# A change to a kernel

A Trainium2 kernel in raw Bass. Each change is traced through the code before it is run; then its result is given, and at the end why.

## The inputs

From the reference program:

~~~python
kernel_name = 'mk_seq_preln_d2_jaxref_r8_0d22b3'
~~~

The reference program's inputs, by name, type and shape:

~~~text
L0_attn_x: float32 [8, 512, 128]
L0_attn_Wq: float32 [128, 128]
L0_attn_Wk: float32 [128, 128]
L0_attn_Wv: float32 [128, 128]
L0_attn_Wbeta: float32 [128, 16]
L0_attn_Wg: float32 [128, 128]
L0_attn_Wout: float32 [128, 128]
L0_attn_ln_g: float32 [128]
L0_attn_ln_b: float32 [128]
L0_ffn_rw1: float32 [128, 512]
L0_ffn_rb1: float32 [512]
L0_ffn_rw2: float32 [512, 8]
L0_ffn_rb2: float32 [8]
L0_ffn_ew1: float32 [8, 128, 512]
L0_ffn_eb1: float32 [8, 512]
L0_ffn_ew2: float32 [8, 512, 128]
L0_ffn_eb2: float32 [8, 128]
L1_attn_ln_w: float32 [128]
L1_attn_ln_b: float32 [128]
L1_attn_Wq: float32 [128, 64]
L1_attn_Wk: float32 [128, 64]
L1_attn_Wv: float32 [128, 128]
L1_attn_gk_w1: float32 [128, 16]
L1_attn_gk_w2: float32 [16, 64]
L1_attn_gk_b2: float32 [64]
L1_attn_Wg: float32 [128, 128]
L1_attn_rms_w: float32 [8]
L1_attn_Wo: float32 [128, 128]
L1_attn_W1: float32 [128, 256]
L1_attn_b1: float32 [256]
L1_attn_W2: float32 [256, 128]
L1_attn_b2: float32 [128]
L1_ffn_router_w: float32 [128, 16]
L1_ffn_router_b: float32 [16]
L1_ffn_w1: float32 [16, 128, 256]
L1_ffn_b1: float32 [16, 256]
L1_ffn_w2: float32 [16, 256, 128]
L1_ffn_b2: float32 [16, 128]
~~~

## The kernel

This version passes the check below. Parts that the changes do not touch are left out, as marked.

~~~python
import concourse.bass as bass
from concourse import mybir
from contextlib import ExitStack
class Steps:
    def __init__(self, eng, sem):
        self.eng, self.sem, self.count = eng, sem, 0
    def done(self, ins):
        ins.then_inc(self.sem, 1)
        self.count += 1
        self.eng.wait_ge(self.sem, self.count)
def build(nc, I, out):
    f32, f16, i32, u32 = mybir.dt.float32, mybir.dt.float16, mybir.dt.int32, mybir.dt.uint32
# ... lines 13 to 15 left out
    MUL, ADD, SUB, MAX = ALU.mult, ALU.add, ALU.subtract, ALU.max
    B, T, C = I["L0_attn_x"].shape
    NT = T // 128
    TILES = B * NT
    H = 16
    D = C // H
    DK = 4
    E0, CAP, HC0 = 8, 512, 4
# ... lines 24 to 29 stand in the diff
        def sb(name, shape, dt=f32):
            return ctx.enter_context(nc.sbuf_tensor(name, shape, dt))
        def sem(name):
            return ctx.enter_context(nc.semaphore(name))
        resid = sb("resid", [128, TILES, C])
        A = [sb(f"A{n}", [128, B * T]) for n in range(1, 8)]
        A1, A2, A3, A4, A5, A6, A7 = A
        scratch = sb("scratch", [128, 11 * 1024])
        def carve(k, n=1):
            return scratch[:, k * 1024:(k + n) * 1024]
        ident = sb("ident", [128, 128])
# ... lines 41 to 53 left out
        cols = sb("cols", [128, 76])
        brow = sb("brow", [1, 152])
        bcast = sb("bcast", [128, 152])
        LNG, LNB, RB1, EB1, LNW1, LNB1, AB1, MB1, GKB, RMSW = 0, 1, 2, 6, 38, 39, 40, 42, 74, 75
        w_q, w_k, w_v, w_g, w_o = (sb(n, [128, 128]) for n in ("w_q", "w_k", "w_v", "w_g", "w_o"))
        w_b = sb("w_b", [128, H])
        w_brep = sb("w_brep", [128, 128])
# ... lines 61 to 64 left out
        u_v, u_g, u_o = (sb(n, [128, 128]) for n in ("u_v", "u_g", "u_o"))
        u_qrep, u_krep = sb("u_qrep", [128, DK, 128]), sb("u_krep", [128, DK, 128])
        u_gk1, u_gk2 = sb("u_gk1", [128, 16]), sb("u_gk2", [16, 64])
        u_1, u_2 = sb("u_1", [128, 256]), sb("u_2", [128, 2, C])
        u_r = sb("u_r", [128, E1])
        mb2 = sb("mb2", [E1, C])
# ... lines 71 to 76 left out
        coef1 = sb("coef", [128, TILES, E1])
        coef0 = coef1[:, :, 0:E0]
        PS = ctx.enter_context(nc.psum_tensor("PS", [128, 8, 512], f32))
        def bank(n, k=1):
            return PS[:, n, :] if k == 1 else PS[:, n:n + k, :]
        HEAD = 4
# ... lines 83 to 99 stand in the diff
                   "m0_cT_mm", "m0_hid_mm", "m0_out_mm", "m0_bias_mm", "m1_cT_mm", "m1_hid_mm", "m1_out_mm", "m1_bias_mm",
                   "tr7", "v_mm7", "g_mm7", "g1_mm", "gk_mm", "r1_k", "r1_e", "r1_q", "r1_acc",
                   "rms_mm", "rms_spread", "proj_o1", "tr11", "hid11_mm", "mlp_mm", "tr12", "lg12_mm"],
        }
        signals = {n: sem(n) for v in SIGNALS.values() for n in v}
        def S(name):
            return signals[name]
        def start_signals(eng, who):
            for n in SIGNALS[who]:
                eng.sem_inc(S(n), HEAD)
        stage_done, s_x, s_w, s_wm0, s_wm1, s_out = (
# ... lines 111 to 118 left out
        s_pool = sem("pool_steps0")
        s_var, s_std = sem("token_variances"), sem("token_deviations")
# ... lines 121 to 126 stand in the diff
        o0 = A1
        xT0 = A2
        e0w1 = A6[:, :].rearrange("p (e h) -> p e h", e=E0)
        e0w2 = A7[:, :].rearrange("p (e i c) -> p e i c", e=E0, c=C)
        z = A1[:, :].rearrange("p (n c) -> p n c", c=C)
        hT1, v1, sg1 = A2, A3, A4
# ... lines 133 to 141 stand in the diff
        def pair(k):
            return carve(k).rearrange("p (j t) -> p j t", j=2)
# ... lines 144 to 153 left out
        sq = halves(5)
        sqk = halves(6)
# ... lines 156 to 165 stand in the diff
        idx = carve(10)[:, 256:512].bitcast(u32).rearrange("p (n e) -> p n e", e=8)
        idf = carve(10)[:, 512:640].rearrange("p (n e) -> p n e", e=4)
        oh0, oh1, picked, place = (carve(8)[:, k * 256:(k + 1) * 256].rearrange("p (n e) -> p n e", e=E0)
# ... lines 169 to 172 left out
        def _(sp):
            xv = I["L0_attn_x"].rearrange("b (n p) c -> b p n c", p=128)
            for b in range(B):
                sp.dma_start(resid[:, b * NT:(b + 1) * NT, :], xv[b]).then_inc(s_x, 16)
            count = 0
            def load(dst, src):
                nonlocal count
                sp.dma_start(dst, src).then_inc(s_w, 16)
# ... lines 181 to 217 left out
            load(mb2[:, :], I["L1_ffn_b2"])
            assert count == W_LOADS
            sp.wait_ge(stage_done, 4 * 4)
# ... lines 221 to 228 stand in the diff
                sp.dma_start(ov[b], resid[:, b * NT:(b + 1) * NT, :]).then_inc(s_out, 16)
            sp.wait_ge(s_out, 16 * B)
        @block.gpsimd
        def _(pool):
# ... lines 233 to 277 left out
                pool.tensor_tensor(bk0[:, c], k0[:, c], bk0[:, c], MUL).then_inc(S("bk_ready"), 1)
# ... lines 279 to 284 left out
            def additions(pre, v, pairs):
                for b in range(B):
                    for p in range(pairs):
# ... lines 288 to 290 left out
                        pool.tensor_tensor(cbuf[p % 2], cs[p % 2],
                                           v[:, bts(b, T)].unsqueeze(1).to_broadcast([128, 2, T]),
                                           MUL).then_inc(S(pre + "c"), 1)
            additions("r0_", v0, D // 2)
            stage_end(pool, 3)
            for b in range(B):
                u = b % 2
                pool.wait_ge(S("y_ready"), at(b))
                pool.wait_ge(S("proj_o"), at(b, 2))
                pool.tensor_tensor(yg[u], y[u], sg0[:, bts(b, T)], MUL).then_inc(S("yg_ready"), 1)
# ... lines 301 to 308 stand in the diff
            A_ = nc.scalar.activation
            def norm_std(n):
                act.wait_ge(s_var, n + 1)
                A_(rstd[:, :], var[:, :], ACT.Sqrt, bias=epsc[:, 0:1]).then_inc(s_std, 1)
            start_signals(act, "act")
            act.wait_ge(s_const, 1)
            act.wait_ge(s_colsT, 1)
            A_(cols[:, :], bank(0)[:, 0:76], ACT.Copy)
# ... lines 317 to 338 stand in the diff
                A_(sq[b % 2], q0[:, bts(b, T)], ACT.Square)
                A_(sqk[b % 2], k0[:, bts(b, T)], ACT.Square).then_inc(S("sq_k"), 1)
# ... lines 341 to 343 left out
            for b in range(B):
                c = bts(b, T)
                act.wait_ge(S("q_norm"), at(b))
                A_(q_hl[:, 0, c], q0[:, c], ACT.Copy).then_inc(S("q_high"), 1)
                act.wait_ge(S("bk_ready"), at(b))
                A_(bk_hl[:, 0, c], bk0[:, c], ACT.Copy).then_inc(S("bk_high"), 1)
            stage_end(act, 2)
            def outputs(pre, dst, b, u, pairs):
                act.wait_ge(S(pre + "acc"), at(b * pairs + pairs - 1))
                A_(dst[:, bts(b, T)], bank(6 + u), ACT.Copy).then_inc(S(pre + "o"), 1)
# ... lines 354 to 381 left out
            with act.Fori(0, B // 2) as i:
                for u in range(2):
# ... lines 384 to 387 left out
                    for h in range(HC0):
                        act.wait_ge(S("hid5_mm"), at(b * HC0 + h))
                        A_(hid[u][:, h, :], bank(2 + h), ACT.Relu,
                           bias=cols[:, RB1 + h:RB1 + h + 1]).then_inc(S("hid5"), 1)
# ... lines 392 to 394 left out
            def experts(pre, E, HC, coef, func, bias0):
                with act.Fori(0, B) as b:
                    act.wait_ge(S(pre + "cT_mm"), at(b, 1))
                    A_(cstage[:, :, 0:E], coef[:, bts(b, NT), :], ACT.Copy).then_inc(S(pre + "cs"), 1)
                    act.wait_ge(S(pre + "cT_mm"), at(b))
                    act.wait_ge(S(pre + "bias_mm"), at(b, 1))
                    A_(cT[0:E, :], bank(6)[0:E, :], ACT.Copy).then_inc(S(pre + "cT"), 1)
                    for e in range(E):
                        n = b * E + e
                        act.wait_ge(S(pre + "out_mm"), at(n, 2))
                        for h in range(HC):
                            act.wait_ge(S(pre + "hid_mm"), at(n * HC + h))
                            A_(hid[e % 2][:, h, :], bank((e * HC + h) % 4), func,
                               bias=cols[:, bias0 + e * HC + h:bias0 + e * HC + h + 1]).then_inc(S(pre + "hid"), 1)
            experts("m0_", E0, HC0, coef0, ACT.Relu, EB1)
# ... lines 410 to 431 stand in the diff
            st.done(A_(gb, ga, ACT.Exp, scale=-1.0))
            A_(ga, gb, ACT.Ln, bias=1.0).then_inc(s_ln, 1)
            act.wait_ge(s_log, 1)
            st.done(A_(gate, gb, ACT.Exp, scale=1.0 / GATE_NORM))
            A_(gate_hl[:, 0, :], gate, ACT.Copy).then_inc(s_high, 1)
            stage_end(act, 8)
            def keys(b, u, first):
                for p in range(DK // 2):
                    n = b * (DK // 2) + p
                    act.wait_ge(S("r1_k"), at(n))
                    act.wait_ge(S("r1_c"), at(n, 2))
                    A_(cs[p % 2], bank(0, 2), ACT.Copy).then_inc(S("r1_coef"), 1)
# ... lines 444 to 452 left out
            for b in range(B):
                act.wait_ge(S("rms_mm"), at(b, 2))
                A_(sq[b % 2], o1[:, bts(b, T)], ACT.Square).then_inc(S("o1_sq"), 1)
            act.wait_ge(S("rms_mm"), at(B - 1))
# ... lines 457 to 488 stand in the diff
            V = nc.vector
            TT, TS, STT = V.tensor_tensor, V.tensor_scalar, V.scalar_tensor_tensor
            def tile_stats(src, b):
                for t in range(NT):
                    last = V.bn_stats(stats[:, b * NT + t, :], src[:, b * NT + t, :])
                return last
            def norm_scalars(st, n):
# ... lines 496 to 501 left out
                STT(out=var[:, :], in0=var[:, :], scalar=1.0 / C, in1=tmpb[:, :], op0=MUL, op1=ADD).then_inc(s_var, 1)
                dve.wait_ge(s_std, n + 1)
                st.done(V.reciprocal(rstd[:, :], rstd[:, :]))
            def normalise(dst, src, b):
                for t in range(NT):
                    g = b * NT + t
                    last = TS(dst(t), src[:, g, :], mean[:, bass.ds(g, 1)], rstd[:, bass.ds(g, 1)], SUB, MUL)
                return last
# ... lines 510 to 512 left out
            with dve.Fori(0, B) as b:
                tile_stats(resid, b).then_inc(S("stats0"), 1)
# ... lines 515 to 520 left out
            for k in range(DK):
                V.tensor_copy(u_krep[:, k, :].rearrange("p (h i) -> p h i", i=D),
                              u_k[:, :].rearrange("p (h k) -> p k h", k=DK)[:, k, :].unsqueeze(2).to_broadcast([128, H, D]))
                TS(u_qrep[:, k, :].rearrange("p (h i) -> p h i", i=D),
# ... lines 525 to 540 stand in the diff
                half = slice(512 * s, 512 * s + 512)
                st.done(TS(nrm[:, half], nrm[:, half], 1e-12, None, MAX))
                V.reciprocal(rn[:, half], nrm[:, half]).then_inc(s_rn, 1)
            for b in range(B):
                c = bts(b, T)
                dve.wait_ge(S("rk_mm"), at(b))
                TT(k0[:, c], k0[:, c], bank(4 + b % 2), MUL).then_inc(S("bk_in"), 1)
                dve.wait_ge(S("rq_mm"), at(b))
                TT(q0[:, c], q0[:, c], bank(2 + b % 2), MUL).then_inc(S("q_norm"), 1)
            stage_end(dve, 2)
            def beta_kk(b, p):
# ... lines 552 to 554 left out
                TT(kk[p % 2], cs[p % 2], k0[:, bts(b, T)].unsqueeze(1).to_broadcast([128, 2, T]),
                   MUL).then_inc(S("r0_kk"), 1)
# ... lines 557 to 585 left out
            def add_projection(b, dst, proj, added, stat):
                u = b % 2
                dve.wait_ge(S(proj), at(b))
                xs = dst[:, b * NT:(b + 1) * NT, :]
# ... lines 590 to 647 left out
            def combine(pre, E, coef, final):
                with dve.Fori(0, B) as b:
                    xs = resid[:, bts(b, NT), :]
                    dve.wait_ge(S(pre + "bias_mm"), at(b))
                    TT(xs, xs, bank(7).rearrange("p (n c) -> p n c", c=C), ADD).then_inc(S(pre + "bias"), 1)
                    dve.wait_ge(S(pre + "bias"), at(b))
                    for e in range(E):
                        n = b * E + e
                        dve.wait_ge(S(pre + "out_mm"), at(n))
                        for t in range(NT):
                            g = b * NT + t
                            last = STT(out=resid[:, g, :], in0=bank(4 + e % 2)[:, t * C:(t + 1) * C],
                                       scalar=coef[:, g, e:e + 1], in1=resid[:, g, :], op0=MUL, op1=ADD)
                        last.then_inc(S(pre + "acc"), 1)
                        dve.wait_ge(S(pre + "acc"), at(n))
                    if not final:
                        tile_stats(resid, b).then_inc(S(pre + "stats"), 1)
# ... lines 665 to 668 left out
            with dve.Fori(0, B) as b:
                normalise(lambda t: z[:, b * NT + t, :], resid, b).then_inc(S("z_ready"), 1)
                dve.wait_ge(S("z_ready"), at(b))
# ... lines 672 to 687 stand in the diff
            TT(gb, gm, ga, SUB).then_inc(s_log, 1)
            dve.wait_ge(s_high, 1)
            TT(gate_hl[:, 1, :], gate, gate_hl[:, 0, :], SUB)
# ... lines 691 to 699 left out
            V.reciprocal(rn[:, 0:512], nrm[:, 0:512]).then_inc(s_rmsr, 1)
            for b in range(B):
                u = b % 2
                dve.wait_ge(S("rms_spread"), at(b))
                TT(y[u], o1[:, bts(b, T)], bank(3 + u), MUL).then_inc(S("y1_raw"), 1)
                dve.wait_ge(S("y1_raw"), at(b))
                dve.wait_ge(S("proj_o1"), at(b, 2))
                STT(out=yg[u], in0=y[u], scalar=cols[:, RMSW:RMSW + 1], in1=sg1[:, bts(b, T)],
                    op0=MUL, op1=MUL).then_inc(S("yg1_ready"), 1)
                if b >= 1:
                    add_projection(b - 1, z, "proj_o1", "z_added", "stats10")
            add_projection(B - 1, z, "proj_o1", "z_added", "stats10")
# ... lines 712 to 742 stand in the diff
            dve.wait_ge(s_exp12, 1)
            st.done(V.tensor_reduce(out=tmpa[:, :], in_=coef1[:, :, :], axis=AX, op=ADD))
            st.done(V.reciprocal(tmpa[:, :], tmpa[:, :]))
# ... lines 746 to 756 left out
            for k in range(TOP1):
                st.done(one_hot(oh, k, E1))
                if k == 0:
                    st.done(TT(coef1[:, :, :], oh, over(top[:, :, k], E1), MUL))
# ... lines 761 to 768 stand in the diff
            def mm(o, l, r, start=True, stop=True):
                return nc.tensor.matmul(o, l, r, start=start, stop=stop)
            def tile(v, t):
                return v[:, t * 128:(t + 1) * 128]
            def transposes(dst, src):
                for t in range(NT):
                    last = nc.tensor.transpose(tile(dst, t), src[:, t, :], ident[:, :])
                return last
            def tokens_out(dst, act_T, w):
                for t in range(NT):
                    last = mm(tile(dst, t), tile(act_T, t), w)
                return last
            start_signals(pe, "pe")
            pe.wait_ge(s_const, 1)
            pe.wait_ge(s_w, 16 * W_LOADS)
# ... lines 784 to 806 stand in the diff
                pe.wait_ge(S("sq_k"), at(b))
                mm(bank(0), window, sq[b % 2], start=b == 0, stop=b == B - 1)
                mm(bank(1), window, sqk[b % 2], start=b == 0, stop=b == B - 1).then_inc(S("ss_k"), 1)
            pe.wait_ge(s_rn, 2)
            for b in range(B):
                pe.wait_ge(S("bk_in"), at(b, 2))
                mm(bank(4 + b % 2), expand[:, b, :], rn[:, 512:1024]).then_inc(S("rk_mm"), 1)
                pe.wait_ge(S("q_norm"), at(b, 2))
                mm(bank(2 + b % 2), expand[:, b, :], rn[:, 0:512]).then_inc(S("rq_mm"), 1)
# ... lines 816 to 903 left out
            def experts(pre, E, HC, x_T, w1, w2, b2):
                with pe.Fori(0, B) as b:
                    def hidden(e):
                        for h in range(HC):
                            n = (b * E + e) * HC + h
                            pe.wait_ge(S(pre + "hid"), at(n, 4))
                            mm(bank((e * HC + h) % 4), w1[:, e, h * 128:(h + 1) * 128],
                               x_T[:, bts(b, T)]).then_inc(S(pre + "hid_mm"), 1)
                    def outputs(e):
                        n = b * E + e
                        pe.wait_ge(S(pre + "hid"), at(n * HC + HC - 1))
                        pe.wait_ge(S(pre + "acc"), at(n, 2))
                        for t in range(NT):
                            for h in range(HC):
                                last = mm(tile(bank(4 + e % 2), t), tile(hid[e % 2][:, h, :], t), w2[:, e, h, :],
                                          start=h == 0, stop=h == HC - 1)
                        last.then_inc(S(pre + "out_mm"), 1)
                    pe.wait_ge(S(pre + "cs"), at(b))
                    pe.wait_ge(S(pre + "cT"), at(b, 1))
                    for t in range(NT):
                        last = nc.tensor.transpose(tile(bank(6)[0:E, :], t), cstage[:, t, 0:E], ident[:, :])
                    last.then_inc(S(pre + "cT_mm"), 1)
                    hidden(0)
                    pe.wait_ge(S(pre + "cT"), at(b))
                    pe.wait_ge(S(pre + "bias"), at(b, 1))
                    tokens_out(bank(7), cT[0:E, :], b2[:, :]).then_inc(S(pre + "bias_mm"), 1)
                    for e in range(E):
                        if e < E - 1:
                            hidden(e + 1)
                        outputs(e)
# ... lines 934 to 956 stand in the diff
                P = DK // 2
                for p in range(P):
# ... lines 959 to 964 left out
                    picked_pair(2, lambda j: pickg[:, u, 2 * p + j, :], gate_hl, half).then_inc(S("r1_e"), 1)
# ... lines 966 to 985 left out
            def project1(b):
# ... lines 987 to 989 left out
                tokens_out(bank(5 + u), yg[u], u_o[:, :]).then_inc(S("proj_o1"), 1)
            for b in range(B):
                pe.wait_ge(S("y1_raw"), at(b, 2))
                mm(bank(3 + b % 2), expand[:, b, :], rn[:, 0:512]).then_inc(S("rms_spread"), 1)
                if b:
# ... lines 995 to 1032 stand in the diff
        "L0_attn_ln_g", "L0_attn_ln_b", "L0_ffn_rw1", "L0_ffn_rb1", "L0_ffn_rw2", "L0_ffn_rb2", "L0_ffn_ew1",
        "L0_ffn_eb1", "L0_ffn_ew2", "L0_ffn_eb2", "L1_attn_ln_w", "L1_attn_ln_b", "L1_attn_Wq", "L1_attn_Wk",
# ... lines 1035 to 1053 left out
~~~

## The check

Each version is built for the chip and then run in the instruction-level simulator with its race detector on. The run must end, and the outputs must be finite and agree with the reference within bounds. A version can fail by a data race, a semaphore race, a deadlock, NaN or inf, wrong values, a read of memory that it has not written, or a refusal by the build. The simulator fills memory that was never written with NaN and refuses most reads of bytes that still belong to an earlier tile.

## Change 1, to the kernel above

~~~diff
--- before.py
+++ after.py
@@ -24,6 +24,7 @@
     E1, TOP1, HC1 = 16, 4, 2
     EPS = 1e-5
     GATE_NORM = 16.0
+    SCALE = 1024.0
     bts = bass.ts
     ctx = ExitStack()
     with ctx:
@@ -83,17 +84,17 @@
         def at(n, k=0):
             return n + (HEAD + 1 - k)
         SIGNALS = {
-            "pool": ["bk_ready", "bk_low", "r0_c", "r1_c", "yg_ready"],
+            "pool": ["bk_ready", "m1_low", "r0_c", "r1_c", "yg_ready"],
             "act": ["xT1", "q_copied", "k_copied", "beta", "sgm1", "sq_k", "q_high", "bk_high",
                     "r0_coef", "r0_decay", "r0_o", "o_sq", "xT5", "hid5",
-                    "m0_cs", "m0_cT", "m0_hid", "m1_cs", "m1_cT", "m1_hid",
+                    "m0_cs", "m0_cT", "m0_hid", "m1_cs", "m1_cT", "m1_hid", "m1_high",
                     "hT7", "g1", "gk_copied", "sgm7", "r1_coef", "r1_o", "o1_sq", "hT11", "hid11",
-                    "xs12", "xs_copied"],
+                    "xs12", "x_high"],
             "dve": ["stats0", "xn1", "v_copied", "sg_1", "bk_in", "q_norm", "r0_kk", "r0_scanned", "r0_prod",
                     "y_raw", "y_ready", "x_added", "stats4", "xn5", "lg5_added", "m0_bias", "m0_acc", "m0_stats",
                     "m1_bias", "m1_acc", "z_ready", "z_stats", "xn7", "v_copied7", "sg_7",
                     "r1_scanned", "r1_prod", "y1_raw", "yg1_ready", "z_added", "stats10",
-                    "xn11", "x_z", "x_b2", "mlp_added", "stats11", "xn12", "lg12_added"],
+                    "xn11", "x_z", "x_b2", "mlp_added", "stats11", "xn12", "x_low", "lg12_added"],
             "pe": ["tr1", "proj_q", "proj_k", "proj_b", "proj_g", "proj_v", "ss_k", "rk_mm", "rq_mm",
                    "r0_bk", "r0_q", "r0_acc", "centred", "o_var", "o_spread", "proj_o",
                    "tr5", "hid5_mm", "lg5_mm",
@@ -121,6 +122,14 @@
         def stage_end(eng, k):
             eng.drain().then_inc(stage_done, 1)
             eng.wait_ge(stage_done, 4 * (k + 1))
+        def skewed(eng, body):
+            for b in range(2):
+                body(b, b % 2, b == 0, False, 0)
+            with eng.Fori(1, B // 2 - 1) as i:
+                for u in range(2):
+                    body(2 * i + u, u, False, False, i)
+            for b in range(B - 2, B):
+                body(b, b % 2, False, b == B - 1, b // 2)
         q0, k0, v0, sg0, bk0 = A1, A2, A3, A4, A5
         q_hl = A6[:, :].bitcast(f16).rearrange("p (s n) -> p s n", s=2)
         bk_hl = A7[:, :].bitcast(f16).rearrange("p (s n) -> p s n", s=2)
@@ -133,9 +142,10 @@
         gate = A5[:, 0:2048]
         gate_hl = A5[:, 2048:4096].bitcast(f16).rearrange("p (s n) -> p s n", s=2)
         o1 = A3
-        xT1 = A2
-        e1w1 = A6[:, :].rearrange("p (e h) -> p e h", e=E1)
-        e1w2 = A7[:, :].rearrange("p (e i c) -> p e i c", e=E1, c=C)
+        x_hl = A2[:, :].bitcast(f16).rearrange("p (s n) -> p s n", s=2)
+        e1w1, e1w2 = A6, A7
+        w1_hl = A3[:, :].bitcast(f16).rearrange("p (s n) -> p s n", s=2)
+        w2_hl = A4[:, :].bitcast(f16).rearrange("p (s n) -> p s n", s=2)
         xn = [carve(0)[:, u * 512:(u + 1) * 512].rearrange("p (n c) -> p n c", c=C) for u in range(2)]
         xT = [carve(1)[:, u * 512:(u + 1) * 512] for u in range(2)]
         sgm = [carve(2)[:, u * 512:(u + 1) * 512] for u in range(2)]
@@ -156,10 +166,13 @@
         nrm = carve(7)
         rn = carve(8)
         hid = [carve(2 * u + 2, 2).rearrange("p (i t) -> p i t", i=4) for u in range(2)]
-        cstage = carve(6)[:, 0:64].rearrange("p (n e) -> p n e", n=4)
-        cT = carve(7)[0:16, 0:512]
+        cstage = carve(8)[:, 0:64].rearrange("p (n e) -> p n e", n=4)
+        cT = carve(8)[0:16, 512:1024]
         g1s = carve(7)[0:16, 0:512]
         hT2 = halves(8)
+        h_full = [carve(n) for n in range(2)]
+        h_high = [carve(4 + n)[:, 0:512].bitcast(f16) for n in range(4)]
+        h_low = [carve(4 + n)[:, 512:1024].bitcast(f16) for n in range(4)]
         logits = carve(9)[:, 0:512].rearrange("p (n e) -> p n e", n=TILES)
         ga, gb, gm = (scratch[:, 2048 * k:2048 * (k + 1)] for k in range(3))
         top = carve(10)[:, 0:256].rearrange("p (n e) -> p n e", e=8)
@@ -221,8 +234,9 @@
             sp.dma_start(e0w1, I["L0_ffn_ew1"].rearrange("e c h -> c e h")).then_inc(s_wm0, 16)
             sp.dma_start(e0w2, I["L0_ffn_ew2"].rearrange("e (i p) c -> p e i c", p=128)).then_inc(s_wm0, 16)
             sp.wait_ge(stage_done, 4 * 7)
-            sp.dma_start(e1w1, I["L1_ffn_w1"].rearrange("e c h -> c e h")).then_inc(s_wm1, 16)
-            sp.dma_start(e1w2, I["L1_ffn_w2"].rearrange("e (i p) c -> p e i c", p=128)).then_inc(s_wm1, 16)
+            sp.dma_start(e1w1[:, :].rearrange("p (e h) -> p e h", e=E1), I["L1_ffn_w1"].rearrange("e c h -> c e h")).then_inc(s_wm1, 16)
+            sp.dma_start(e1w2[:, :].rearrange("p (e i c) -> p e i c", e=E1, c=C),
+                         I["L1_ffn_w2"].rearrange("e (i p) c -> p e i c", p=128)).then_inc(s_wm1, 16)
             ov = out.rearrange("b (n p) c -> b p n c", p=128)
             for b in range(B):
                 sp.wait_ge(S("m1_acc"), at((b + 1) * E1 - 1))
@@ -301,8 +315,19 @@
             for k in range(4, 9):
                 stage_end(pool, k)
             additions("r1_", v1, DK // 2)
-            for k in range(9, 13):
-                stage_end(pool, k)
+            stage_end(pool, 9)
+            stage_end(pool, 10)
+            pool.wait_ge(s_wm1, 32)
+            for w, hl in ((e1w1, w1_hl), (e1w2, w2_hl)):
+                st.done(pool.tensor_scalar(w[:, :], w[:, :], SCALE, 1.0, MUL, MUL))
+                st.done(pool.tensor_copy(hl[:, 0, :], w[:, :]))
+                st.done(pool.tensor_tensor(hl[:, 1, :], w[:, :], hl[:, 0, :], SUB))
+            stage_end(pool, 11)
+            stage_end(pool, 12)
+            for n in range(B * E1):
+                pool.wait_ge(S("m1_high"), at(n))
+                pool.wait_ge(S("m1_out_mm"), at(n, 4))
+                pool.tensor_tensor(h_low[n % 4], h_full[n % 2], h_high[n % 4], SUB).then_inc(S("m1_low"), 1)
             pool.drain().then_inc(stage_done, 1)
         @block.scalar
         def _(act):
@@ -317,22 +342,25 @@
             A_(bcast[:, :], bank(1)[:, 0:152], ACT.Copy)
             norm_std(0)
             stage_end(act, 0)
-            with act.Fori(0, B // 2) as i:
-                for u in range(2):
-                    b = 2 * i + u
-                    c = bts(b, T)
-                    act.wait_ge(S("tr1"), at(b))
-                    act.wait_ge(S("proj_v"), at(b, 2))
-                    A_(xT[u], bank(u), ACT.Copy).then_inc(S("xT1"), 1)
-                    act.wait_ge(S("proj_q"), at(b))
-                    A_(q0[:, c], bank(2), ACT.Copy).then_inc(S("q_copied"), 1)
-                    act.wait_ge(S("proj_k"), at(b))
-                    A_(k0[:, c], bank(3), ACT.Copy).then_inc(S("k_copied"), 1)
-                    act.wait_ge(S("proj_b"), at(b))
-                    A_(bk0[:, c], bank(6), ACT.Sigmoid).then_inc(S("beta"), 1)
-                    act.wait_ge(S("proj_g"), at(b))
-                    act.wait_ge(S("sg_1"), at(b, 2))
-                    A_(sgm[u], bank(5), ACT.Sigmoid).then_inc(S("sgm1"), 1)
+            def xT_copy(b, u):
+                act.wait_ge(S("tr1"), at(b))
+                act.wait_ge(S("proj_v"), at(b, 2))
+                A_(xT[u], bank(u), ACT.Copy).then_inc(S("xT1"), 1)
+            def stage1(b, u, first, last, i):
+                c = bts(b, T)
+                if not last:
+                    xT_copy(b + 1, 1 - u)
+                act.wait_ge(S("proj_q"), at(b))
+                A_(q0[:, c], bank(2), ACT.Copy).then_inc(S("q_copied"), 1)
+                act.wait_ge(S("proj_k"), at(b))
+                A_(k0[:, c], bank(3), ACT.Copy).then_inc(S("k_copied"), 1)
+                act.wait_ge(S("proj_b"), at(b))
+                A_(bk0[:, c], bank(6), ACT.Sigmoid).then_inc(S("beta"), 1)
+                act.wait_ge(S("proj_g"), at(b))
+                act.wait_ge(S("sg_1"), at(b, 2))
+                A_(sgm[u], bank(5), ACT.Sigmoid).then_inc(S("sgm1"), 1)
+            xT_copy(0, 0)
+            skewed(act, stage1)
             stage_end(act, 1)
             for b in range(B):
                 act.wait_ge(S("ss_k"), at(b, 2))
@@ -410,22 +438,25 @@
             norm_std(2)
             stage_end(act, 6)
             norm_std(3)
-            with act.Fori(0, B // 2) as i:
-                for u in range(2):
-                    b = 2 * i + u
-                    half = slice(64 * u, 64 * u + 64)
-                    act.wait_ge(S("tr7"), at(b))
-                    A_(hT1[:, bts(b, T)], bank(u), ACT.Identity, scale=cols[:, LNW1:LNW1 + 1],
-                       bias=cols[:, LNB1:LNB1 + 1]).then_inc(S("hT7"), 1)
-                    act.wait_ge(S("g1_mm"), at(b))
-                    act.wait_ge(S("gk_mm"), at(b, 1))
-                    A_(g1s, bank(4)[0:16, :], ACT.Copy).then_inc(S("g1"), 1)
-                    act.wait_ge(S("gk_mm"), at(b))
-                    A_(gate[half, bts(i, T)], bank(5)[half, :], ACT.Identity,
-                       bias=cols[half, GKB:GKB + 1]).then_inc(S("gk_copied"), 1)
-                    act.wait_ge(S("g_mm7"), at(b))
-                    act.wait_ge(S("sg_7"), at(b, 2))
-                    A_(sgm[u], bank(3), ACT.Sigmoid).then_inc(S("sgm7"), 1)
+            def hT_copy(b, u):
+                act.wait_ge(S("tr7"), at(b))
+                A_(hT1[:, bts(b, T)], bank(u), ACT.Identity, scale=cols[:, LNW1:LNW1 + 1],
+                   bias=cols[:, LNB1:LNB1 + 1]).then_inc(S("hT7"), 1)
+            def stage7(b, u, first, last, i):
+                half = slice(64 * u, 64 * u + 64)
+                act.wait_ge(S("g1_mm"), at(b))
+                act.wait_ge(S("gk_mm"), at(b, 1))
+                A_(g1s, bank(4)[0:16, :], ACT.Copy).then_inc(S("g1"), 1)
+                if not last:
+                    hT_copy(b + 1, 1 - u)
+                act.wait_ge(S("g_mm7"), at(b))
+                act.wait_ge(S("sg_7"), at(b, 2))
+                A_(sgm[u], bank(3), ACT.Sigmoid).then_inc(S("sgm7"), 1)
+                act.wait_ge(S("gk_mm"), at(b))
+                A_(gate[half, bts(i, T)], bank(5)[half, :], ACT.Identity,
+                   bias=cols[half, GKB:GKB + 1]).then_inc(S("gk_copied"), 1)
+            hT_copy(0, 0)
+            skewed(act, stage7)
             stage_end(act, 7)
             st = Steps(act, s_act)
             st.done(A_(ga, gate, ACT.Abs))
@@ -457,32 +488,57 @@
             A_(nrm[:, 0:512], bank(0), ACT.Sqrt, scale=1.0 / D, bias=epsc[:, 0:1]).then_inc(s_rms, 1)
             norm_std(4)
             stage_end(act, 10)
-            with act.Fori(0, B // 2) as i:
-                for u in range(2):
-                    b = 2 * i + u
-                    act.wait_ge(S("tr11"), at(b))
-                    act.wait_ge(S("hid11_mm"), at(2 * b + 1, 4))
-                    A_(hT2[u], bank(u), ACT.Identity, scale=cols[:, LNW1:LNW1 + 1],
-                       bias=cols[:, LNB1:LNB1 + 1]).then_inc(S("hT11"), 1)
-                    act.wait_ge(S("mlp_mm"), at(b, 2))
-                    for h in range(2):
-                        act.wait_ge(S("hid11_mm"), at(2 * b + h))
-                        A_(hid[u][:, h, :], bank(2 + h), ACT.Gelu,
-                           bias=cols[:, AB1 + h:AB1 + h + 1]).then_inc(S("hid11"), 1)
+            def hT2_copy(b, u):
+                act.wait_ge(S("tr11"), at(b))
+                act.wait_ge(S("hid11_mm"), at(2 * b + 1, 4))
+                A_(hT2[u], bank(u), ACT.Identity, scale=cols[:, LNW1:LNW1 + 1],
+                   bias=cols[:, LNB1:LNB1 + 1]).then_inc(S("hT11"), 1)
+            def stage11(b, u, first, last, i):
+                act.wait_ge(S("mlp_mm"), at(b, 2))
+                for h in range(2):
+                    act.wait_ge(S("hid11_mm"), at(2 * b + h))
+                    A_(hid[u][:, h, :], bank(2 + h), ACT.Gelu,
+                       bias=cols[:, AB1 + h:AB1 + h + 1]).then_inc(S("hid11"), 1)
+                if not last:
+                    hT2_copy(b + 1, 1 - u)
+            hT2_copy(0, 0)
+            skewed(act, stage11)
             norm_std(5)
             stage_end(act, 11)
-            with act.Fori(0, B // 2) as i:
-                for u in range(2):
-                    b = 2 * i + u
-                    act.wait_ge(S("tr12"), at(b))
-                    act.wait_ge(S("lg12_mm"), at(b, 2))
-                    A_(xT[u], bank(u), ACT.Copy).then_inc(S("xs12"), 1)
-                    act.wait_ge(S("xs12"), at(b))
-                    A_(xT1[:, bts(b, T)], xT[u], ACT.Copy).then_inc(S("xs_copied"), 1)
+            def xs_copy(b, u):
+                act.wait_ge(S("tr12"), at(b))
+                act.wait_ge(S("lg12_mm"), at(b, 2))
+                act.wait_ge(S("x_low"), at(b, 2))
+                A_(xT[u], bank(u), ACT.Copy).then_inc(S("xs12"), 1)
+                act.wait_ge(S("xs12"), at(b))
+                A_(x_hl[:, 0, bts(b, T)], xT[u], ACT.Copy).then_inc(S("x_high"), 1)
+            def stage12(b, u, first, last, i):
+                if not last:
+                    xs_copy(b + 1, 1 - u)
+            xs_copy(0, 0)
+            skewed(act, stage12)
             act.wait_ge(s_sub, 1)
             A_(coef1[:, :, :], logits, ACT.Exp).then_inc(s_exp12, 1)
             stage_end(act, 12)
-            experts("m1_", E1, HC1, coef1, ACT.Gelu, MB1)
+            def coefficients(b):
+                act.wait_ge(S("m1_cT_mm"), at(b, 1))
+                A_(cstage, coef1[:, bts(b, NT), :], ACT.Copy).then_inc(S("m1_cs"), 1)
+                act.wait_ge(S("m1_cT_mm"), at(b))
+                act.wait_ge(S("m1_bias_mm"), at(b, 1))
+                A_(cT, bank(6)[0:E1, :], ACT.Copy).then_inc(S("m1_cT"), 1)
+            with act.Fori(0, B) as b:
+                for e in range(E1):
+                    n = b * E1 + e
+                    act.wait_ge(S("m1_low"), at(n, 2))
+                    for h in range(HC1):
+                        act.wait_ge(S("m1_hid_mm"), at(n * HC1 + h))
+                        A_(h_full[e % 2][:, h * T:(h + 1) * T], bank((e * HC1 + h) % 4), ACT.Gelu, scale=1.0 / SCALE,
+                           bias=cols[:, MB1 + e * HC1 + h:MB1 + e * HC1 + h + 1]).then_inc(S("m1_hid"), 1)
+                    act.wait_ge(S("m1_hid"), at(n * HC1 + HC1 - 1))
+                    act.wait_ge(S("m1_out_mm"), at(n, 4))
+                    A_(h_high[e % 4], h_full[e % 2], ACT.Copy).then_inc(S("m1_high"), 1)
+                    if e == 1:
+                        coefficients(b)
             act.drain().then_inc(stage_done, 1)
         @block.vector
         def _(dve):
@@ -525,16 +581,19 @@
                    u_q[:, :].rearrange("p (h k) -> p k h", k=DK)[:, k, :].unsqueeze(2).to_broadcast([128, H, D]),
                    float(DK) ** -0.5, None, MUL)
             stage_end(dve, 0)
-            with dve.Fori(0, B // 2) as i:
-                for u in range(2):
-                    b = 2 * i + u
-                    c = bts(b, T)
-                    dve.wait_ge(S("tr1"), at(b, 2))
-                    normalise(lambda t: xn[u][:, t, :], resid, b).then_inc(S("xn1"), 1)
-                    dve.wait_ge(S("sgm1"), at(b))
-                    TT(sg0[:, c], bank(5), sgm[u], MUL).then_inc(S("sg_1"), 1)
-                    dve.wait_ge(S("proj_v"), at(b))
-                    V.tensor_copy(v0[:, c], bank(4)).then_inc(S("v_copied"), 1)
+            def xn_ahead(b, u, src, transposed, ready):
+                dve.wait_ge(S(transposed), at(b, 2))
+                normalise(lambda t: xn[u][:, t, :], src, b).then_inc(S(ready), 1)
+            def stage1(b, u, first, last, i):
+                c = bts(b, T)
+                if not last:
+                    xn_ahead(b + 1, 1 - u, resid, "tr1", "xn1")
+                dve.wait_ge(S("sgm1"), at(b))
+                TT(sg0[:, c], bank(5), sgm[u], MUL).then_inc(S("sg_1"), 1)
+                dve.wait_ge(S("proj_v"), at(b))
+                V.tensor_copy(v0[:, c], bank(4)).then_inc(S("v_copied"), 1)
+            xn_ahead(0, 0, resid, "tr1", "xn1")
+            skewed(dve, stage1)
             stage_end(dve, 1)
             for s in range(2):
                 dve.wait_ge(s_nrm, s + 1)
@@ -672,16 +731,16 @@
                 tile_stats(z, b).then_inc(S("z_stats"), 1)
             dve.wait_ge(S("z_stats"), at(B - 1))
             norm_scalars(st, 3)
-            with dve.Fori(0, B // 2) as i:
-                for u in range(2):
-                    b = 2 * i + u
-                    c = bts(b, T)
-                    dve.wait_ge(S("tr7"), at(b, 2))
-                    normalise(lambda t: xn[u][:, t, :], z, b).then_inc(S("xn7"), 1)
-                    dve.wait_ge(S("v_mm7"), at(b))
-                    V.tensor_copy(v1[:, c], bank(2)).then_inc(S("v_copied7"), 1)
-                    dve.wait_ge(S("sgm7"), at(b))
-                    TT(sg1[:, c], bank(3), sgm[u], MUL).then_inc(S("sg_7"), 1)
+            def stage7(b, u, first, last, i):
+                c = bts(b, T)
+                if not last:
+                    xn_ahead(b + 1, 1 - u, z, "tr7", "xn7")
+                dve.wait_ge(S("v_mm7"), at(b))
+                V.tensor_copy(v1[:, c], bank(2)).then_inc(S("v_copied7"), 1)
+                dve.wait_ge(S("sgm7"), at(b))
+                TT(sg1[:, c], bank(3), sgm[u], MUL).then_inc(S("sg_7"), 1)
+            xn_ahead(0, 0, z, "tr7", "xn7")
+            skewed(dve, stage7)
             stage_end(dve, 7)
             st.done(TS(gm, gate, 0.0, None, ALU.min))
             dve.wait_ge(s_ln, 1)
@@ -712,31 +771,33 @@
             dve.wait_ge(S("stats10"), at(B - 1))
             norm_scalars(st, 4)
             stage_end(dve, 10)
-            with dve.Fori(0, B // 2) as i:
-                for u in range(2):
-                    b = 2 * i + u
-                    dve.wait_ge(S("tr11"), at(b, 2))
-                    normalise(lambda t: xn[u][:, t, :], z, b).then_inc(S("xn11"), 1)
-                    xs, zs = resid[:, bts(b, NT), :], z[:, bts(b, NT), :]
-                    TT(xs, xs, zs, ADD).then_inc(S("x_z"), 1)
-                    dve.wait_ge(S("x_z"), at(b))
-                    TT(xs, xs, bcast[:, 24:152].unsqueeze(1).to_broadcast([128, NT, C]), ADD).then_inc(S("x_b2"), 1)
-                    dve.wait_ge(S("x_b2"), at(b))
-                    dve.wait_ge(S("mlp_mm"), at(b))
-                    TT(xs, xs, bank(4 + u).rearrange("p (n c) -> p n c", c=C), ADD).then_inc(S("mlp_added"), 1)
-                    dve.wait_ge(S("mlp_added"), at(b))
-                    tile_stats(resid, b).then_inc(S("stats11"), 1)
+            def stage11(b, u, first, last, i):
+                if not last:
+                    xn_ahead(b + 1, 1 - u, z, "tr11", "xn11")
+                xs, zs = resid[:, bts(b, NT), :], z[:, bts(b, NT), :]
+                TT(xs, xs, zs, ADD).then_inc(S("x_z"), 1)
+                dve.wait_ge(S("x_z"), at(b))
+                TT(xs, xs, bcast[:, 24:152].unsqueeze(1).to_broadcast([128, NT, C]), ADD).then_inc(S("x_b2"), 1)
+                dve.wait_ge(S("x_b2"), at(b))
+                dve.wait_ge(S("mlp_mm"), at(b))
+                TT(xs, xs, bank(4 + u).rearrange("p (n c) -> p n c", c=C), ADD).then_inc(S("mlp_added"), 1)
+                dve.wait_ge(S("mlp_added"), at(b))
+                tile_stats(resid, b).then_inc(S("stats11"), 1)
+            xn_ahead(0, 0, z, "tr11", "xn11")
+            skewed(dve, stage11)
             dve.wait_ge(S("stats11"), at(B - 1))
             norm_scalars(st, 5)
             stage_end(dve, 11)
-            with dve.Fori(0, B // 2) as i:
-                for u in range(2):
-                    b = 2 * i + u
-                    dve.wait_ge(S("tr12"), at(b, 2))
-                    normalise(lambda t: xn[u][:, t, :], resid, b).then_inc(S("xn12"), 1)
-                    dve.wait_ge(S("lg12_mm"), at(b))
-                    TT(logits[:, bts(b, NT), :], bank(6)[:, 0:NT * E1].rearrange("p (n e) -> p n e", e=E1),
-                       bcast[:, 8:8 + E1].unsqueeze(1).to_broadcast([128, NT, E1]), ADD).then_inc(S("lg12_added"), 1)
+            def stage12(b, u, first, last, i):
+                if not last:
+                    xn_ahead(b + 1, 1 - u, resid, "tr12", "xn12")
+                dve.wait_ge(S("x_high"), at(b))
+                TT(x_hl[:, 1, bts(b, T)], xT[u], x_hl[:, 0, bts(b, T)], SUB).then_inc(S("x_low"), 1)
+                dve.wait_ge(S("lg12_mm"), at(b))
+                TT(logits[:, bts(b, NT), :], bank(6)[:, 0:NT * E1].rearrange("p (n e) -> p n e", e=E1),
+                   bcast[:, 8:8 + E1].unsqueeze(1).to_broadcast([128, NT, E1]), ADD).then_inc(S("lg12_added"), 1)
+            xn_ahead(0, 0, resid, "tr12", "xn12")
+            skewed(dve, stage12)
             dve.wait_ge(S("lg12_added"), at(B - 1))
             st.done(V.tensor_reduce(out=tmpa[:, :], in_=logits, axis=AX, op=MAX))
             TT(logits, logits, over(tmpa[:, :], E1), SUB).then_inc(s_sub, 1)
@@ -761,8 +822,25 @@
                 else:
                     st.done(TT(ohw, oh, over(top[:, :, k], E1), MUL))
                     st.done(TT(coef1[:, :, :], coef1[:, :, :], ohw, ADD))
+            TS(mb2[:, :], mb2[:, :], SCALE, None, MUL)
+            TS(coef1[:, :, :], coef1[:, :, :], 1.0 / SCALE, None, MUL)
             stage_end(dve, 12)
-            combine("m1_", E1, coef1, True)
+            with dve.Fori(0, B) as b:
+                for e in range(E1):
+                    n = b * E1 + e
+                    dve.wait_ge(S("m1_out_mm"), at(n))
+                    dve.wait_ge(S("m1_acc"), at(n, 1))
+                    for t in range(NT):
+                        g = b * NT + t
+                        last = STT(out=resid[:, g, :], in0=bank(4 + e % 2)[:, t * C:(t + 1) * C],
+                                   scalar=coef1[:, g, e:e + 1], in1=resid[:, g, :], op0=MUL, op1=ADD)
+                    last.then_inc(S("m1_acc"), 1)
+                    if e == 4:
+                        dve.wait_ge(S("m1_acc"), at(n))
+                        dve.wait_ge(S("m1_bias_mm"), at(b))
+                        xs = resid[:, bts(b, NT), :]
+                        TT(xs, xs, bank(7).rearrange("p (n c) -> p n c", c=C), ADD).then_inc(S("m1_bias"), 1)
+                        dve.wait_ge(S("m1_bias"), at(b))
             dve.drain().then_inc(stage_done, 1)
         @block.tensor
         def _(pe):
@@ -784,23 +862,21 @@
             nc.tensor.transpose(bank(0)[:, 0:76], rows[:, :], ident[0:76, 0:76])
             mm(bank(1)[:, 0:152], ones[0:1, :], brow[:, :]).then_inc(s_colsT, 1)
             stage_end(pe, 0)
-            with pe.Fori(0, B // 2) as i:
-                for u in range(2):
-                    b = 2 * i + u
-                    pe.wait_ge(S("xn1"), at(b))
-                    pe.wait_ge(S("xT1"), at(b, 2))
-                    transposes(bank(u), xn[u]).then_inc(S("tr1"), 1)
-                    pe.wait_ge(S("xT1"), at(b))
-                    pe.wait_ge(S("q_copied"), at(b, 1))
-                    mm(bank(2), w_q[:, :], xT[u]).then_inc(S("proj_q"), 1)
-                    pe.wait_ge(S("k_copied"), at(b, 1))
-                    mm(bank(3), w_k[:, :], xT[u]).then_inc(S("proj_k"), 1)
-                    pe.wait_ge(S("beta"), at(b, 1))
-                    mm(bank(6), w_brep[:, :], xT[u]).then_inc(S("proj_b"), 1)
-                    pe.wait_ge(S("sg_1"), at(b, 1))
-                    mm(bank(5), w_g[:, :], xT[u]).then_inc(S("proj_g"), 1)
-                    pe.wait_ge(S("v_copied"), at(b, 1))
-                    mm(bank(4), w_v[:, :], xT[u]).then_inc(S("proj_v"), 1)
+            def transpose_ahead(b, u, ready, copied, done):
+                pe.wait_ge(S(ready), at(b))
+                pe.wait_ge(S(copied), at(b, 2))
+                transposes(bank(u), xn[u]).then_inc(S(done), 1)
+            def stage1(b, u, first, last, i):
+                if not last:
+                    transpose_ahead(b + 1, 1 - u, "xn1", "xT1", "tr1")
+                pe.wait_ge(S("xT1"), at(b))
+                for n, w, free, done in ((2, w_q, "q_copied", "proj_q"), (3, w_k, "k_copied", "proj_k"),
+                                         (6, w_brep, "beta", "proj_b"), (5, w_g, "sg_1", "proj_g"),
+                                         (4, w_v, "v_copied", "proj_v")):
+                    pe.wait_ge(S(free), at(b, 1))
+                    mm(bank(n), w[:, :], xT[u]).then_inc(S(done), 1)
+            transpose_ahead(0, 0, "xn1", "xT1", "tr1")
+            skewed(pe, stage1)
             stage_end(pe, 1)
             for b in range(B):
                 window = headsum[:, 112 - H * b:240 - H * b]
@@ -934,23 +1010,22 @@
             pe.wait_ge(s_wm0, 32)
             experts("m0_", E0, HC0, xT0, e0w1, e0w2, eb2)
             stage_end(pe, 6)
-            with pe.Fori(0, B // 2) as i:
-                for u in range(2):
-                    b = 2 * i + u
-                    h_T = hT1[:, bts(b, T)]
-                    pe.wait_ge(S("xn7"), at(b))
-                    pe.wait_ge(S("hT7"), at(b, 2))
-                    transposes(bank(u), xn[u]).then_inc(S("tr7"), 1)
-                    pe.wait_ge(S("hT7"), at(b))
-                    pe.wait_ge(S("g1"), at(b, 1))
-                    mm(bank(4)[0:16, :], u_gk1[:, :], h_T).then_inc(S("g1_mm"), 1)
-                    pe.wait_ge(S("v_copied7"), at(b, 1))
-                    mm(bank(2), u_v[:, :], h_T).then_inc(S("v_mm7"), 1)
-                    pe.wait_ge(S("g1"), at(b))
-                    pe.wait_ge(S("gk_copied"), at(b, 1))
-                    mm(bank(5)[64 * u:64 * u + 64, :], u_gk2[:, :], g1s).then_inc(S("gk_mm"), 1)
-                    pe.wait_ge(S("sg_7"), at(b, 1))
-                    mm(bank(3), u_g[:, :], h_T).then_inc(S("g_mm7"), 1)
+            def stage7(b, u, first, last, i):
+                h_T = hT1[:, bts(b, T)]
+                pe.wait_ge(S("hT7"), at(b))
+                pe.wait_ge(S("g1"), at(b, 1))
+                mm(bank(4)[0:16, :], u_gk1[:, :], h_T).then_inc(S("g1_mm"), 1)
+                if not last:
+                    transpose_ahead(b + 1, 1 - u, "xn7", "hT7", "tr7")
+                pe.wait_ge(S("v_copied7"), at(b, 1))
+                mm(bank(2), u_v[:, :], h_T).then_inc(S("v_mm7"), 1)
+                pe.wait_ge(S("sg_7"), at(b, 1))
+                mm(bank(3), u_g[:, :], h_T).then_inc(S("g_mm7"), 1)
+                pe.wait_ge(S("g1"), at(b))
+                pe.wait_ge(S("gk_copied"), at(b, 1))
+                mm(bank(5)[64 * u:64 * u + 64, :], u_gk2[:, :], g1s).then_inc(S("gk_mm"), 1)
+            transpose_ahead(0, 0, "xn7", "hT7", "tr7")
+            skewed(pe, stage7)
             stage_end(pe, 7)
             stage_end(pe, 8)
             def recur1(b, half, u, first=False):
@@ -995,38 +1070,84 @@
                     project1(b - 1)
             project1(B - 1)
             stage_end(pe, 10)
-            with pe.Fori(0, B // 2) as i:
-                for u in range(2):
-                    b = 2 * i + u
-                    pe.wait_ge(S("xn11"), at(b))
-                    pe.wait_ge(S("hT11"), at(b, 2))
-                    transposes(bank(u), xn[u]).then_inc(S("tr11"), 1)
-                    pe.wait_ge(S("hT11"), at(b))
+            def mlp_out(b, u):
+                pe.wait_ge(S("hid11"), at(2 * b + 1))
+                pe.wait_ge(S("mlp_added"), at(b, 2))
+                for t in range(NT):
                     for h in range(2):
-                        pe.wait_ge(S("hid11"), at(2 * b + h, 2))
-                        mm(bank(2 + h), tile(u_1, h), hT2[u]).then_inc(S("hid11_mm"), 1)
-                    pe.wait_ge(S("hid11"), at(2 * b + 1))
-                    pe.wait_ge(S("mlp_added"), at(b, 2))
-                    for t in range(NT):
-                        for h in range(2):
-                            last = mm(tile(bank(4 + u), t), tile(hid[u][:, h, :], t), u_2[:, h, :],
-                                      start=h == 0, stop=h == 1)
-                    last.then_inc(S("mlp_mm"), 1)
+                        last = mm(tile(bank(4 + u), t), tile(hid[u][:, h, :], t), u_2[:, h, :],
+                                  start=h == 0, stop=h == 1)
+                last.then_inc(S("mlp_mm"), 1)
+            def stage11(b, u, first, last, i):
+                pe.wait_ge(S("hT11"), at(b))
+                for h in range(2):
+                    pe.wait_ge(S("hid11"), at(2 * b + h, 2))
+                    mm(bank(2 + h), tile(u_1, h), hT2[u]).then_inc(S("hid11_mm"), 1)
+                if not last:
+                    transpose_ahead(b + 1, 1 - u, "xn11", "hT11", "tr11")
+                if not first:
+                    mlp_out(b - 1, 1 - u)
+            transpose_ahead(0, 0, "xn11", "hT11", "tr11")
+            skewed(pe, stage11)
+            mlp_out(B - 1, 1)
             stage_end(pe, 11)
-            with pe.Fori(0, B // 2) as i:
-                for u in range(2):
-                    b = 2 * i + u
-                    pe.wait_ge(S("xn12"), at(b))
-                    pe.wait_ge(S("xs12"), at(b, 2))
-                    transposes(bank(u), xn[u]).then_inc(S("tr12"), 1)
-                    pe.wait_ge(S("xs12"), at(b))
-                    pe.wait_ge(S("lg12_added"), at(b, 1))
-                    for t in range(NT):
-                        last = mm(bank(6)[:, t * E1:(t + 1) * E1], tile(xT[u], t), u_r[:, :])
-                    last.then_inc(S("lg12_mm"), 1)
+            def stage12(b, u, first, last, i):
+                if not last:
+                    transpose_ahead(b + 1, 1 - u, "xn12", "xs12", "tr12")
+                pe.wait_ge(S("xs12"), at(b))
+                pe.wait_ge(S("lg12_added"), at(b, 1))
+                for t in range(NT):
+                    last_mm = mm(bank(6)[:, t * E1:(t + 1) * E1], tile(xT[u], t), u_r[:, :])
+                last_mm.then_inc(S("lg12_mm"), 1)
+            transpose_ahead(0, 0, "xn12", "xs12", "tr12")
+            skewed(pe, stage12)
             stage_end(pe, 12)
-            pe.wait_ge(s_wm1, 32)
-            experts("m1_", E1, HC1, xT1, e1w1, e1w2, mb2)
+            PARTS = ((0, 0), (0, 1), (1, 0))
+            def hidden1(b, e):
+                for h in range(HC1):
+                    n = (b * E1 + e) * HC1 + h
+                    pe.wait_ge(S("m1_hid"), at(n, 4))
+                    w = slice((e * HC1 + h) * 128, (e * HC1 + h) * 128 + 128)
+                    for k, (sw, sx) in enumerate(PARTS):
+                        last = mm(bank((e * HC1 + h) % 4), w1_hl[:, sw, w], x_hl[:, sx, bts(b, T)],
+                                  start=k == 0, stop=k == len(PARTS) - 1)
+                    last.then_inc(S("m1_hid_mm"), 1)
+            def outputs1(b, e):
+                n = b * E1 + e
+                pe.wait_ge(S("m1_low"), at(n))
+                pe.wait_ge(S("m1_acc"), at(n, 2))
+                for t in range(NT):
+                    for k, (sh, sw) in enumerate(PARTS):
+                        for h in range(HC1):
+                            w = slice((e * HC1 + h) * 128, (e * HC1 + h) * 128 + 128)
+                            part = (h_high, h_low)[sh][e % 4][:, h * T + t * 128:h * T + t * 128 + 128]
+                            last = mm(tile(bank(4 + e % 2), t), part, w2_hl[:, sw, w],
+                                      start=k == 0 and h == 0, stop=k == len(PARTS) - 1 and h == HC1 - 1)
+                last.then_inc(S("m1_out_mm"), 1)
+            def bias_term(b):
+                pe.wait_ge(S("m1_cs"), at(b))
+                pe.wait_ge(S("m1_cT"), at(b, 1))
+                for t in range(NT):
+                    last = nc.tensor.transpose(tile(bank(6)[0:E1, :], t), cstage[:, t, :], ident[:, :])
+                last.then_inc(S("m1_cT_mm"), 1)
+            def all_experts(b, last_batch):
+                for e in range(E1):
+                    if e < E1 - 2:
+                        hidden1(b, e + 2)
+                    elif not last_batch:
+                        hidden1(b + 1, e + 2 - E1)
+                    outputs1(b, e)
+                    if e == 1:
+                        bias_term(b)
+                    if e == 3:
+                        pe.wait_ge(S("m1_cT"), at(b))
+                        pe.wait_ge(S("m1_bias"), at(b, 1))
+                        tokens_out(bank(7), cT, mb2[:, :]).then_inc(S("m1_bias_mm"), 1)
+            hidden1(0, 0)
+            hidden1(0, 1)
+            with pe.Fori(0, B - 1) as b:
+                all_experts(b, False)
+            all_experts(B - 1, True)
             pe.drain().then_inc(stage_done, 1)
 W_LOADS = 34
 _INS = ["L0_attn_x", "L0_attn_Wq", "L0_attn_Wk", "L0_attn_Wv", "L0_attn_Wbeta", "L0_attn_Wg", "L0_attn_Wout",
~~~

### Trace

1. Hunks in order.
 - `SCALE`; the signal lists lose `bk_low` and `xs_copied`, and gain `m1_low`, `m1_high`, `x_high`, `x_low`.
 - `skewed` runs bodies for b=0,1, then a `Fori`, then the last two.
 - `x_hl` on A2; `w1_hl`, `w2_hl` on A3, A4; `cstage`, `cT` move to carve 8; `h_full`, `h_high`, `h_low` on carves 0, 1, 4 to 7.
 - SP: loads of A6, A7 respelt.
 - Pool: weight split after stage 10, then a loop making `h_low`.
 - ACT, DVE, PE: stages 1, 7, 11, 12 rewritten with work for b+1 issued ahead; the m1 stage rewritten with fp16 parts.

2. Counting rule. `at(n, k)` is n + 5 - k, and the producer first adds HEAD = 4. So `at(b)` needs b+1 real increments and `at(b, k)` needs b+1-k. `window = headsum[:, 112 - H * b:240 - H * b]` suits B = 8, and `n=4` in the carved views gives NT = 4, T = 512. `skewed` then runs b = 0, 1; i = 1, 2 giving b = 2..5; and b = 6, 7. All eight trips occur once; `last` is true only at 7 and `first` only at 0.

3. New names and space. `x_hl` is 8192 fp16 per partition, equal to the 16 KiB of A2. Each weight tensor has 16·256 = 4096 elements, so its two fp16 halves fill A3 and A4. Growth in SBUF is nil. Are A3 (`o1`) and A4 (`sg1`) still being read when Pool writes them? Their readers on DVE, `TT(y[u], o1...)` and `STT(... in1=sg1...)`, come before DVE's `stage_end(dve, 10)`, ACT's `Square` of `o1` comes before `stage_end(act, 10)`, and Pool passes `stage_end(pool, 10)` only at 44 arrivals after drains. Closed by that barrier. Pool's `st` is set in left-out lines; the same holds for any use of `bk_low`. `s_pool` does exist. No verdict rests on these.

4. Pool split. Each of the three operations goes through `st.done`, which waits on its own completion, so the cross-core hazard that the Trainium skill describes on its GPSIMD page does not arise. The loads are awaited by `pool.wait_ge(s_wm1, 32)`, two loads of 16. All operands are in SBUF.

5. Stage 1. Can `xT[1-u]` be overwritten while PE reads it? `xT_copy(b+1)` waits `proj_v` at(b+1, 2), i.e. b increments, so b-1 has finished its last matmul. Bank 1-u is rewritten by `transpose_ahead(b+1)` only after xT1(b-1). `xn[1-u]` is rewritten only after tr1(b-1). For progress: PE at b needs xn1(b+1), which DVE issues first in its body b, after body b-1 finished with proj_v(b-1). PE issued proj_v(b-1) in its own body b-1, so nothing is circular.

6. Stage 7. PE body b: g1_mm(b), transpose(b+1), v_mm7(b), g_mm7(b), gk_mm(b). DVE body b-1 ends on v_mm7(b-1) and sgm7(b-1). ACT gives sgm7(b-1) after `hT_copy(b)`, which needs tr7(b), from PE body b-1 and xn7(b) at the head of DVE body b-1. All are earlier, so the chain resolves. `g1s` is guarded by gk_mm(b-1), and bank 5 by gk_copied(b-1).

7. Stage 11. PE's body does, in order: hid11_mm(b); `transpose_ahead(b + 1, 1 - u, "xn11", "hT11", "tr11")`; then `mlp_out(b - 1, 1 - u)`. DVE's body does `xn_ahead(b + 1, ...)`, the two additions into `resid`, then `dve.wait_ge(S("mlp_mm"), at(b))`. Does the delay of `mlp_out` by one trip fit DVE, which is only one trip ahead with `xn11`? The trips by hand:
 - DVE prologue: xn11(0), semaphore xn11 = 5. Body 0: tr11 at(1, 2) = 4 holds, xn11(1), semaphore 6. Additions x_z and x_b2. Then it waits for mlp_mm >= 5, which stands at 4.
 - PE prologue: transposes(0). Body 0: waits hT11 at 5, given by ACT's `hT2_copy(0, 0)`; hid11_mm twice; `transpose_ahead(1)` waits xn11 >= 6, met; `first` is true, so no `mlp_out`.
 - ACT body 0: mlp_mm at(0, 2) = 3 holds; two Gelus; `hT2_copy(1)`, giving hT11 = 6.
 - PE body 1: hT11 >= 6 holds; hid11_mm for h = 0, 1 follows the Gelus of b = 0; `transpose_ahead(2, 0)` waits xn11 >= 7.

8. Who gives xn11 its value 7? Only DVE's `xn_ahead(2, ...)`, at the head of body 1. DVE enters body 1 after body 0, which is held at mlp_mm >= 5. The only increment of mlp_mm is in `mlp_out`, first called as `mlp_out(0, 0)` in PE body 1, after the blocked `pe.wait_ge(S(ready), at(b))`. PE waits for DVE and DVE waits for PE. Does HEAD offer slack? It is already counted: 4 + 2 = 6 < 7 and 4 < 5. ACT in body 1 needs mlp_mm at(1, 2) = 4, so it does its Gelus, then waits for tr11(2) in `hT2_copy(2)`; it releases neither. Pool sits at stage 11's end. The cycle does not depend on timing.

9. Stage 12. PE body b issues lg12_mm(b) in the same trip, so DVE's body b-1 can end before PE needs xn12(b+1). `x_low` waits for `x_high`, and the rewriting of `xT[u]` waits for both lg12_mm and x_low of b-2. No cycle.

10. m1 stage, if it were reached. `hidden1` runs two experts ahead; its bank reuse waits for m1_hid at(n, 4). `h_full[e % 2]` waits for m1_low at(n, 2), and `h_high`, `h_low` wait for m1_out_mm at(n, 4). `coefficients(b)` at e = 1 comes after m1_high of that expert, so PE can reach `bias_term`. DVE's bias at e = 4 follows PE's bias matmul at e = 3. Nothing stuck was found here.

11. Weighing. Stages 1 and 7 come before the fault and hold. The cycle in stage 11 is reached on every schedule at PE's body 1, before any output from the new expert code. The forecast is a deadlock: PE held on `xn11`, DVE held on `mlp_mm`.

Verdict before the run: it deadlocks (chance of passing: 3 in 100).

### Result

The version deadlocked.

~~~text
DeadlockException: Deadlock detected!
simulate(): machine quiescent with 16 timeline(s) still parked — deadlock:
  Core 0: DVE waits for PE, PE waits for DVE.
  The program has branches, so an instruction said to be still to come may never run.
  Core 0: DVE is stuck at I-3934 (Ten
~~~

## Trying a fix

Steps 7 and 8 found this fault. The message's DVE and PE are its `mlp_mm` and `xn11` waits; I-3934 belongs to DVE, and the text is cut at `(Ten`. `mlp_out(b - 1, 1 - u)` has to precede `transpose_ahead` for b+1 in PE's body.

~~~diff
--- before.py
+++ after.py
@@ -1084,8 +1084,8 @@
                     pe.wait_ge(S("hid11"), at(2 * b + h, 2))
                     mm(bank(2 + h), tile(u_1, h), hT2[u]).then_inc(S("hid11_mm"), 1)
+                if not first:
+                    mlp_out(b - 1, 1 - u)
                 if not last:
                     transpose_ahead(b + 1, 1 - u, "xn11", "hT11", "tr11")
-                if not first:
-                    mlp_out(b - 1, 1 - u)
             transpose_ahead(0, 0, "xn11", "hT11", "tr11")
             skewed(pe, stage11)
~~~

In PE body 1, `mlp_out(0, 0)` needs only the two Gelus of b = 0, already issued by ACT. It raises `mlp_mm` to 5, so DVE reaches `xn_ahead(2, ...)` and `xn11` becomes 7. Later trips repeat this, and `mlp_out(7)` still follows the loop. Counts and space stay unchanged. The remaining risk is a fault hidden in stage 12 or the fp16 expert code, where a recount of waits finds none. Chance of passing: 88 in 100.

The patched version passed the check.

The run confirms that the cycle is gone and that stage 12 and the expert stage pass the check; the patched version was not run on a chip. The swap cures the fault. The transposes for b+1 now stand behind `mlp_out(b - 1, 1 - u)`, but DVE issues `xn11` for b+1 only after its `mlp_mm` wait for b-1, so they had to follow it in any case. By the printed waits, moving DVE's `mlp_mm` wait one trip later, together with the addition and the `tile_stats` behind it, would also break the cycle.

## Why change 1 failed

An engine runs its stream in order, so a wait also holds every increment written after it. Before the change, PE issued the output matmuls of b before it waited for `xn11` of b+1, so DVE's `mlp_mm` wait could end. The same waits would hang a chip too: the Trainium skill's page on debugging hangs lists an unsatisfiable set of semaphore waits as a cause of hangs (not run).

The trace in hindsight. The forecast of a deadlock was right, and steps 7 and 8 decided it. Step 3 left Pool's `st` and any use of `bk_low` to left-out lines, and step 2 inferred B, NT and T from printed slices.

To carry over. When a change puts a wait ahead of an engine's output, follow that wait back through every engine that it depends on, with the counts already given. Check that none of them needs the output now held behind the wait before it can give the awaited increment. In a software pipeline, running the first trips of each engine by hand, until each of its waits needs a real increment, and the last trips too, shows this.
